# A change to a kernel

A Trainium2 kernel in raw Bass. Each change is traced through the code before it is run; then its result is given, and at the end why.

## The inputs

From the reference program:

~~~python
kernel_name = 'mk_seq_postln_d1_jaxref_r8_aa1f2b'
~~~

The reference program's inputs, by name, type and shape:

~~~text
L0_attn_x: float32 [1, 1024, 512]
L0_attn_Wq: float32 [512, 512]
L0_attn_Wkv: float32 [512, 256]
L0_attn_Wo: float32 [512, 512]
L0_attn_bo: float32 [512]
L0_ffn_gate_q: int32 [1792, 512]
L0_ffn_gate_absmax: float32 [14336]
L0_ffn_up_q: int32 [1792, 512]
L0_ffn_up_absmax: float32 [14336]
L0_ffn_down_q: int32 [512, 1792]
L0_ffn_down_absmax: float32 [14336]
~~~

## The kernel

This version passes the check below. Parts that the changes do not touch are left out, as marked.

~~~python
from contextlib import ExitStack
import numpy as np
import concourse.bass as bass
import concourse.mybir as mybir
F32, F32R, BF16, I32 = mybir.dt.float32, mybir.dt.float32r, mybir.dt.bfloat16, mybir.dt.int32
ALU, ACT, AX = mybir.AluOpType, mybir.ActivationFunctionType, mybir.AxisListType
P = 128
T, D, H, G = 1024, 512, 32, 8
HD = D // H
REP = H // G
KC = D // P
TT = T // P
HALF, NH = 512, T // 512
M = 1792
MT = M // P
BLOCK = 64
UNIT = 512
UNITS = 3 * MT
EPS = 1e-5
NEG = -3.0e38
SCALE = 1.0 / HD ** 0.5
Q_PART = (0, 0, 0, 1, 1, 2)
K_PART = (0, 1, 2, 0, 1, 0)
STACK = HD * len(Q_PART)
MROW = STACK
STACKM = STACK + 3
CODE = np.array([-1.0, -0.6961928009986877, -0.5250730514526367, -0.39491748809814453,
# ... lines 28 to 30 left out
ZERO_AT = 7
def hinges(side, starts):
    def fma(a, u, b):
        return np.float32(np.float64(a) * u + np.float64(b))
    def ulps(v, n):
        return (np.array([v], np.float32).view(np.int32) + np.int32(n)).view(np.float32)[0]
    want = {v: side * CODE[ZERO_AT + side * v] for v in range(1 + (8 if side > 0 else 7))}
    total, terms = {v: np.float32(0) for v in want}, []
    def search(v0):
        pts = [v for v in (v0, v0 + 1) if v in want]
        rest = [np.float64(want[v]) - np.float64(total[v]) for v in pts]
        slope = np.float32(rest[1] - rest[0] if len(pts) == 2 else 2 * rest[0])
        for da in sorted(range(-400, 401), key=abs):
            a = ulps(slope, da)
            for db in range(-3, 4):
                b = ulps(np.float32(rest[0] - np.float64(a) * v0), db) if v0 else np.float32(0)
                if (all(total[v] + max(fma(a, v, b), np.float32(0)) == want[v] for v in pts)
                        and all(fma(a, v, b) <= 0 for v in range(-8, v0))):
                    return a, b
        raise ValueError(v0)
# ... lines 51 to 56 left out
RIGHT, LEFT = hinges(1, (1, 3, 5, 7)), hinges(-1, (0, 2, 4, 6))
R0, R1, R2, R3, L1, L2, L3, L0 = range(8)
NLINE = 7
LINES = RIGHT + LEFT[1:]
SLOPE_L0 = LEFT[0][0]
LEAD = 8
MAX_TILES = [(i, kh, r) for i, kh in [(1, 0), (0, 0), (3, 0), (2, 0), (5, 1), (4, 1), (4, 0), (5, 0), (6, 0),
                                      (7, 0), (7, 1), (6, 1)] for r in range(REP)]
NMAX = len(MAX_TILES)
STEPS = [(qh, kt, pr) for qh in range(NH) for kt in range(4 * (qh + 1)) for pr in range(2)]
NST = len(STEPS)
NPV = NST // 2
EARLY_UNITS = 4
LOOP_UNITS = (2, 2, 1)
ATTN_UNITS = EARLY_UNITS + 2 * sum(LOOP_UNITS) + 4
NW = (UNITS - ATTN_UNITS) // 2
FREE = 1
def width(i, kh):
    return min(HALF, (i + 1) * P - kh * HALF)
def q_from(qh, kt):
    return max(qh * HALF, kt * P)
def build_program(nc, t):
    ctx = ExitStack()
    with ctx:
        base = (nc.sbuf_base + 63) // 64 * 64
        def at(name, kib, shape, dt):
            return nc.alloc_sbuf_tensor_at(name, shape, dt, offset=base + int(kib * 1024))
        xres = at("xres", 0, [P, TT, D], F32)
        ident_f = at("ident_f", 16, [P, P], F32)
# ... lines 86 to 88 left out
        row_max = at("row_max", 17.25, [P, 3, 32], F32)
# ... lines 90 to 97 left out
        codes = [at("codes_a", 46, [P, UNIT], I32), at("codes_b", 67, [P, UNIT], I32)]
        scales = [at("scales_a", 48, [P, UNIT], F32), at("scales_b", 69, [P, UNIT], F32)]
# ... lines 100 to 106 left out
        E = 115
# ... lines 108 to 121 left out
        neg_max = at("neg_max", E + 49, [32, 3, P], BF16)
        neg_max_f = at("neg_max_f", E + 49.75, [32, P], F32)
# ... lines 124 to 134 left out
        hid_hi = [at("hid_hi0", E, [P, MT, P], F32R), at("hid_hi1", E + 72, [P, MT, P], F32R)]
        hid_lo = [at("hid_lo0", E + 7, [P, MT, P], F32R), at("hid_lo1", E + 79, [P, MT, P], F32R)]
        ps = nc.alloc_psum_tensor("ps", [P, 8, HALF], F32)
        B_MAX, B_CTX, B_TR = 4, 6, 7
        def sem(name):
            return ctx.enter_context(nc.semaphore(name))
        def sems(*names):
            return [sem(n) for n in names]
# ... lines 143 to 146 left out
        bo_added, proj, v_proj, v_ready, v_staged = sems("bo_added", "proj", "v_proj", "v_ready", "v_staged")
# ... lines 148 to 150 left out
        max_scores, max_done, max_all, max_T = sems("max_scores", "max_done", "max_all", "max_T")
        nm_h, nm_r, nm_m, nm_all, mrow_in = sems("nm_h", "nm_r", "nm_m", "nm_all", "mrow_in")
        st_ready, exp_done, pv_done, ctx_evac = sems("st_ready", "exp_done", "pv_done", "ctx_evac")
# ... lines 154 to 156 left out
        codes_in = [sem(f"codes_in{b}") for b in range(2)]
        scales_in = [sem(f"scales_in{b}") for b in range(2)]
        u_ready, line_ready, right_sum, left_pool, left_dve = sems("u_ready", "line_ready", "right_sum", "left_pool", "left_dve")
        dq_l0, dq_code, dq_w = sems("dq_l0", "dq_code", "dq_w")
        gu_hi_s, gu_lo_s = sems("gu_hi_s", "gu_lo_s")
        attn_out, ln_y, ln_st, ln_ag, ln_sd, ln_rs, ln_b, ln_x = sems(
            "attn_out", "ln_y", "ln_st", "ln_ag", "ln_sd", "ln_rs", "ln_b", "ln_x")
# ... lines 164 to 167 left out
        KQ = [("k", 0, 0), ("k", 0, 1)] + [("q", mt, hf) for mt in range(KC) for hf in range(NH)]
        NKQ = len(KQ)
        EARLY_MAX = 6
        def unit_slot(n):
            if isinstance(n, int) and n >= MT:
                return hid[:, (n - MT) // 2, (n - MT) % 2 * UNIT:((n - MT) % 2 + 1) * UNIT]
            return w_down[:, bass.ds(n, 1), :].rearrange("p a n -> p (a n)")
        def window_slot(j, which):
            return hid[:, bass.ds(j + (ATTN_UNITS - MT) // 2, 1), which * UNIT:(which + 1) * UNIT].rearrange(
                "p a n -> p (a n)")
        @block.sync
        def _(sp):
            def load_stack(buf, g):
                for blk, part in enumerate(Q_PART):
                    sp.dma_start(q_stack[buf][HD * blk:HD * (blk + 1), :],
                                 t["q_scr"][part, bass.ds(g * REP * HD, REP * HD), :].rearrange(
                                     "(d r) t -> d (r t)", r=REP)).then_inc(stack_in[buf], 16)
                for blk, part in enumerate(K_PART):
                    sp.dma_start(k_stack[buf][HD * blk:HD * (blk + 1), :],
                                 t["k_scr"][part, bass.ds(g * HD, HD), :]).then_inc(stack_in[buf], 16)
            def mrows(buf, g):
                sp.wait_ge(nm_all, g + 1)
                for c in range(3):
                    sp.dma_start(q_stack[buf][MROW + c:MROW + c + 1, :].rearrange("a (n q) -> a n q", q=P),
                                 neg_max[:, c, :]).then_inc(mrow_in, 16)
            def store_ctx(g, hf):
                sp.wait_ge(ctx_evac, NH * g + hf + 1 + FREE)
                sp.dma_start(t["ctx_scr"][bass.ds(g, 1), :, hf * HALF:(hf + 1) * HALF].rearrange("a p n -> (a p) n"),
                             ctx_raw[:, hf, :]).then_inc(ctx_stored[hf], 16)
            scr = t["ctx_scr"].rearrange("g (r two d) n -> (g r) two d n", two=2, d=HD)
            def load_ctx(ch):
                for hf in range(NH):
                    sp.wait_ge(ctx_stored[hf], 16 * (2 * (ch + 1) + FREE))
                heads = slice(2 * REP * ch, 2 * REP * (ch + 1))
                if ch:
                    sp.wait_ge(rsum_stored, 16 * ch)
                sp.dma_start(sums[:], scr[heads, 1, 0, :].rearrange("h (a b) -> h a b", a=HD)).then_inc(sums_in, 16)
                if ch:
                    sp.wait_ge(ctx_mul, ch)
                sp.dma_start(ctx_in[:], scr[heads, 0, :, :]).then_inc(ctx_loaded, 16)
                sp.wait_ge(sums_inv, ch + 1)
                sp.dma_start(t["rsum_scr"][ch, :, :].rearrange("h (a b) -> h a b", a=HD), sums[:]).then_inc(rsum_stored, 16)
                sp.wait_ge(rsum_stored, 16 * (ch + 1))
                if ch:
                    sp.wait_ge(ctx_lo_s, ch)
                sp.dma_start(rsum_in[:], t["rsum_scr"][ch, :, :].unsqueeze(1).to_broadcast([2 * REP, HD, T])).then_inc(rsum_loaded, 16)
            for kc in range(KC):
                sp.dma_start(xT_raw[:, kc, :], t["xT"][kc * P:(kc + 1) * P, :]).then_inc(xT_in[kc], 16)
                sp.dma_start(w_raw[:, kc, :], t["w_qkv"][kc * P:(kc + 1) * P, :]).then_inc(w_in[kc], 16)
            for e, (which, mt, hf) in enumerate(KQ):
                sp.wait_ge(parts, e + 1)
                dst = t["k_scr"] if which == "k" else t["q_scr"]
                sp.dma_start(dst[:, mt * P:(mt + 1) * P, hf * HALF:(hf + 1) * HALF].rearrange("c p t -> p c t"),
# ... lines 221 to 224 left out
                    sp.wait_ge(x_lo_s, KC)
                    sp.wait_ge(w_lo_s, KC)
                    load_stack(0, 0)
                if e == 7:
                    load_stack(1, 1)
                    sp.dma_start(xres[:], t["x"].rearrange("(n p) d -> p n d", p=P)).then_inc(xres_in, 16)
                    sp.dma_start(bo_all[:], t["bo"].rearrange("(a n) -> a n", a=1).to_broadcast([P, D])).then_inc(bo_in, 16)
            sp.wait_ge(proj, NKQ)
            sp.dma_start(wo_raw[:], t["wo"].rearrange("(c p) n -> p c n", p=P)).then_inc(wo_in, 16)
            for b in range(2):
                sp.wait_ge(parts_stored[b], 16 * NKQ // 2)
            mrows(0, 0)
            def group(g, c):
                sp.wait_ge(st_ready, NST * g + 1)
                load_stack((c + 2) % 3, g + 2)
                store_ctx(g, 0)
                mrows((c + 1) % 3, g + 1)
                store_ctx(g, 1)
            with sp.Fori(0, 2) as it:
                for c in range(3):
                    group(it * 3 + c, c)
            load_ctx(0)
            store_ctx(6, 0)
            load_ctx(1)
            mrows(1, 7)
            store_ctx(6, 1)
            load_ctx(2)
            store_ctx(7, 0)
            store_ctx(7, 1)
            load_ctx(3)
            with sp.Fori(0, TT) as tt:
                sp.wait_ge(ln_x, TT + tt + 1)
                sp.dma_start(t["out"][bass.ds(tt * P, P), :],
                             xres[:, bass.ds(tt, 1), :].rearrange("p a d -> p (a d)")).then_inc(out_s, 16)
            sp.wait_ge(out_s, 16 * TT)
        @block.gpsimd
        def _(pool):
# ... lines 262 to 271 left out
            N_CONSTS = 12
            def right_add(n, i, buf=0):
                pool.wait_ge(line_ready, n * NLINE + i + 2)
                if i:
                    pool.wait_ge(right_sum, n * 3 + i)
                pool.tensor_tensor(lines[buf][:, R0, :], lines[buf][:, R0, :], lines[buf][:, R1 + i, :],
                                   ALU.add).then_inc(right_sum, 1)
            def weight(n, out, buf, k):
                pool.wait_ge(dq_code, n + 1)
                pool.wait_ge(scales_in[buf], 16 * (k + 1))
                pool.tensor_tensor(out, lines[buf][:, L0, :], scales[buf][:], ALU.mult).then_inc(dq_w, 1)
            def unit(n, out):
                L = lines[0]
                for i in range(3):
                    right_add(n, i)
                pool.wait_ge(dq_l0, n + 1)
                for i, src in enumerate((L1, L2, L3)):
                    pool.wait_ge(line_ready, n * NLINE + i + 5)
                    if i:
                        pool.wait_ge(left_pool, n * 3 + i)
                    pool.tensor_tensor(L[:, L0, :], L[:, L0, :], L[:, src, :], ALU.add).then_inc(left_pool, 1)
                pool.wait_ge(right_sum, n * 3 + 3)
                pool.wait_ge(left_pool, n * 3 + 3)
                pool.tensor_tensor(L[:, L0, :], L[:, R0, :], L[:, L0, :], ALU.subtract).then_inc(dq_code, 1)
                weight(n, out, 0, n)
            def stage_v(buf, g):
                pool.tensor_copy(v_ones[buf][:, :, 0:HD], v_all[:, :, bass.ds(g * HD, HD)]).then_inc(v_staged, 1)
# ... lines 299 to 307 left out
            def group(g, c, n, count):
                pool.wait_ge(pv_done, NPV * g + 1)
                stage_v((c + 1) % 3, g + 1)
                for k in range(count):
                    unit(n + k, unit_slot(n + k))
# ... lines 313 to 317 left out
            for n in (ATTN_UNITS - 2, ATTN_UNITS - 1):
                unit(n, unit_slot(n))
            pool.wait_ge(attn_out, TT)
            with pool.Fori(0, NW) as j:
                n = 2 * j + ATTN_UNITS
# ... lines 323 to 328 left out
                weight(n + 1, window_slot(j, 1), 1, j)
        @block.scalar
        def _(act):
            def load_codes(n, buf=0):
                act.dma_start(codes[buf][:], t["codes"][bass.ds(n, 1), :, :].rearrange("a p n -> (a p) n")).then_inc(codes_in[buf], 16)
            def load_scales(n, buf=0):
                act.dma_start(scales[buf][:], t["scales"][bass.ds(n, 1), :, :].rearrange("a b n -> (a b) n").unsqueeze(1)
                              .to_broadcast([2, BLOCK, UNIT])).then_inc(scales_in[buf], 16)
            def line_pass(n, k, buf=0, prev=1, ahead=1):
                if k == 0:
                    act.wait_ge(u_ready, n + 1)
                    if prev:
                        act.wait_ge(dq_w, n + 1 - prev)
                    load_scales(n, buf)
                    if ahead:
                        load_codes(n + ahead, buf)
                a, b = LINES[k]
                act.activation(lines[buf][:, k, :], us[buf][:], ACT.Relu, bias=b, scale=a).then_inc(line_ready, 1)
            def unit(n, buf=0, prev=1, ahead=1):
                for k in range(NLINE):
                    line_pass(n, k, buf, prev, ahead)
            act.sem_inc(ctx_evac, FREE)
            for hf in range(NH):
                act.sem_inc(ctx_stored[hf], 16 * FREE)
            load_codes(0)
            for kc in range(KC):
                act.wait_ge(xT_in[kc], 16)
                act.activation(xT_hi[:, kc, :], xT_raw[:, kc, :], ACT.Copy).then_inc(x_hi_s, 1)
                act.wait_ge(w_in[kc], 16)
                act.activation(w_hi[:, kc, :], w_raw[:, kc, :], ACT.Copy).then_inc(w_hi_s, 1)
            for e in range(NKQ):
                act.wait_ge(proj, e + 1)
                if e >= 2:
                    act.wait_ge(parts_stored[e % 2], 16 * (e // 2))
                act.activation(qk_parts[:, e % 2, 0, :], ps[:, e % 4, :], ACT.Copy).then_inc(part_h, 1)
                if e == 3:
                    unit(0, prev=0)
                    for hf in range(NH):
                        act.wait_ge(v_proj, hf + 1)
                        act.activation(v_all[:, 4 * hf:4 * hf + 4, :], ps[:, 6 + hf, :], ACT.Copy).then_inc(v_ready, 1)
                if e == 7:
                    unit(1)
            unit(2)
            act.wait_ge(wo_in, 16)
            act.activation(wo_hi[:], wo_raw[:], ACT.Copy).then_inc(wo_hi_s, 1)
            unit(3)
            def evac(g, hf):
                act.wait_ge(pv_done, NPV * g + (4 if hf == 0 else NPV))
                act.wait_ge(ctx_stored[hf], 16 * (g + FREE))
                act.activation(ctx_raw[:, hf, :], ps[:, B_CTX, :], ACT.Copy).then_inc(ctx_evac, 1)
            def split_ctx(ch):
                act.wait_ge(ctx_mul, ch + 1)
                act.activation(ctx_hi[:, ch, :], rsum_in[:], ACT.Copy).then_inc(ctx_hi_s, 1)
            def group(g, n, count, chunks=()):
                at_step = [5 + i for i in range(NLINE)] + [17 + i for i in range(NLINE)]
                for s, (qh, kt, pr) in enumerate(STEPS):
                    w = (qh + 1) * HALF - q_from(qh, kt)
                    act.wait_ge(st_ready, NST * g + s + 1)
                    if s >= 4:
                        act.wait_ge(pv_done, NPV * g + (s - 4) // 2 + 1)
                    act.activation(probs[:, s % 4, :, 0:w], ps[:, 2 * (s % 2):2 * (s % 2) + 2, 0:w], ACT.Exp,
                                   scale=SCALE).then_inc(exp_done, 1)
                    if s == 9:
                        evac(g, 0)
                    if s in at_step and at_step.index(s) < NLINE * count:
                        k = at_step.index(s)
                        line_pass(n + k // NLINE, k % NLINE)
                    for ch, step in chunks:
                        if s == step:
                            split_ctx(ch)
                evac(g, 1)
# ... lines 400 to 405 left out
            def std(n, slot):
                act.wait_ge(ln_ag, n + 1)
                act.activation(ln_std[:, slot, :], ln_mv[:, slot, 1:2], ACT.Sqrt, bias=eps[:]).then_inc(ln_sd, 1)
            def normalise(n, tt, slot):
                act.wait_ge(ln_b, n + 1)
                x_tt = xres[:, bass.ds(tt, 1), :].rearrange("p a d -> p (a d)")
                act.activation(x_tt, x_tt, ACT.Identity, bias=ln_nb[:, slot, :], scale=ln_rstd[:, slot, :]).then_inc(ln_x, 1)
            for tt in range(TT + 2):
# ... lines 414 to 417 left out
                if tt >= 2:
                    act.wait_ge(x1T_ps, tt - 1)
                    act.activation(x1T_hi[:, :, (tt - 2) * P:(tt - 1) * P],
                                   ps[:, tt - 2, :].rearrange("p (c n) -> p c n", c=KC), ACT.Copy).then_inc(x1T_hi_s, 1)
            load_codes(ATTN_UNITS + 1, 1)
            def silu(j, par):
                act.wait_ge(gate_up, 2 * j + 1)
                act.activation(hid[:, bass.ds(j, 1), :].rearrange("p a n -> p (a n)"),
                               ps[:, 4 * par:4 * par + 2, :].rearrange("p a n -> p (a n)"), ACT.Silu).then_inc(silu_s, 1)
            def window(j, par, first=False, ahead=2):
                n = 2 * j + ATTN_UNITS
                unit(n, 0, 1 if first else 2, ahead)
                if not first:
                    act.wait_ge(gu_lo_s, j)
                    silu(j - 1, 1 - par)
                unit(n + 1, 1, 0 if first else 2, ahead)
            window(0, 0, first=True)
            with act.Fori(1, NW - 2, 2) as j:
                window(j, 1)
                window(j + 1, 0)
            window(NW - 1, 1, ahead=0)
            for j in range(NW - 1, MT):
                act.wait_ge(gu_lo_s, j + 1)
                silu(j, j % 2)
                if j == NW - 1:
                    act.wait_ge(dq_w, UNITS)
                half = MT // 2 * (j - NW + 1)
                for i in range(half, min(half + MT // 2, MT)):
                    act.activation(wd_hi[:, i, :], w_down[:, i, :], ACT.Copy).then_inc(wd_hi_s, 1)
            def split_hidden(tt, par):
                act.activation(hid_hi[par][:], hid[:, :, bass.ds(tt * P, P)], ACT.Copy).then_inc(hh_s, 1)
            def out_tile(tt, par, more=True):
                if more:
                    act.wait_ge(down, tt + 1)
                    split_hidden(tt + 2, par)
                std(tt + TT, par)
                normalise(tt + TT, tt, par)
# ... lines 455 to 463 left out
        def _(dve):
            def u_of(n, buf, k, prev):
                dve.wait_ge(codes_in[buf], 16 * (k + 1))
                if prev:
                    dve.wait_ge(line_ready, (n + 1 - prev) * NLINE)
                    dve.wait_ge(dq_l0, n + 1 - prev)
                dve.tensor_scalar(us[buf][:], codes[buf][:], float(-ZERO_AT), None, ALU.add).then_inc(u_ready, 1)
            def first_left(n, buf, prev):
                dve.wait_ge(u_ready, n + 1)
                if prev:
                    dve.wait_ge(dq_w, n + 1 - prev)
                dve.tensor_scalar(lines[buf][:, L0, :], us[buf][:], SLOPE_L0, 0.0, ALU.mult, ALU.max).then_inc(dq_l0, 1)
            def make_u(n, prev=1):
                u_of(n, 0, n, prev)
                first_left(n, 0, prev)
            for b in range(3):
                dve.memset(k_stack[b][MROW:STACKM, :], 1.0).then_inc(k_ones, 1)
            for kc in range(KC):
                dve.wait_ge(x_hi_s, kc + 1)
                dve.tensor_tensor(xT_lo[:, kc, :], xT_raw[:, kc, :], xT_hi[:, kc, :].bitcast(F32), ALU.subtract).then_inc(x_lo_s, 1)
                dve.wait_ge(w_hi_s, kc + 1)
                dve.tensor_tensor(w_lo[:, kc, :], w_raw[:, kc, :], w_hi[:, kc, :].bitcast(F32), ALU.subtract).then_inc(w_lo_s, 1)
            make_u(0, prev=0)
            def evac_parts(e):
                dve.wait_ge(part_h, e + 1)
                if e >= 1:
                    dve.wait_ge(parts, e)
                dve.tensor_tensor(resid[:], ps[:, e % 4, :], qk_parts[:, e % 2, 0, :], ALU.subtract).then_inc(part_r, 1)
                dve.wait_ge(part_r, e + 1)
                dve.tensor_copy(qk_parts[:, e % 2, 1, :], resid[:]).then_inc(part_m, 1)
                dve.wait_ge(part_m, e + 1)
                dve.tensor_tensor(qk_parts[:, e % 2, 2, :], resid[:], qk_parts[:, e % 2, 1, :], ALU.subtract).then_inc(parts, 1)
            def reduce(idx, k, buf):
                i, kh, r = MAX_TILES[k]
                n = width(i, kh)
                dve.wait_ge(max_scores, idx + 1)
                dst = row_max[:, buf, r * TT + i:r * TT + i + 1] if kh == 0 else row_max_hi[:, r, i - 4:i - 3]
                dve.reduce_max(dst, ps[:, B_MAX + k % 2, 0:n], AX.X).then_inc(max_done, 1)
            def combine(g, buf):
                dve.wait_ge(max_done, NMAX * g + NMAX)
                v = row_max[:, buf, :].rearrange("p (r i) -> p r i", r=REP)[:, :, 4:8]
                dve.tensor_tensor(v, v, row_max_hi[:], ALU.max).then_inc(max_all, 1)
            def negate(g, first=False):
                dve.wait_ge(max_T, g + 1)
                if not first:
                    dve.wait_ge(mrow_in, 48 * g)
                tr = ps[0:32, B_TR, 0:P]
                dve.tensor_scalar(neg_max[:, 0, :], tr, -1.0, None, ALU.mult).then_inc(nm_h, 1)
                dve.wait_ge(nm_h, g + 1)
                dve.scalar_tensor_tensor(neg_max_f[:], tr, -1.0, neg_max[:, 0, :], ALU.mult, ALU.subtract).then_inc(nm_r, 1)
                dve.wait_ge(nm_r, g + 1)
                dve.tensor_copy(neg_max[:, 1, :], neg_max_f[:]).then_inc(nm_m, 1)
                dve.wait_ge(nm_m, g + 1)
                dve.tensor_tensor(neg_max[:, 2, :], neg_max_f[:], neg_max[:, 1, :], ALU.subtract).then_inc(nm_all, 1)
            early = 0
            for e in range(NKQ):
# ... lines 520 to 532 left out
            dve.wait_ge(wo_hi_s, 1)
            dve.tensor_tensor(wo_lo[:], wo_raw[:], wo_hi[:].bitcast(F32), ALU.subtract).then_inc(wo_lo_s, 1)
            for k in range(LEAD):
                reduce(NMAX + k, k, 1)
            make_u(3)
            def invert_sums(ch):
                dve.wait_ge(sums_in, 16 * (ch + 1))
                dve.reciprocal(sums[:], sums[:]).then_inc(sums_inv, 1)
            def scale_ctx(ch):
                dve.wait_ge(ctx_loaded, 16 * (ch + 1))
                dve.wait_ge(rsum_loaded, 16 * (ch + 1))
                dve.tensor_tensor(rsum_in[:], ctx_in[:], rsum_in[:], ALU.mult).then_inc(ctx_mul, 1)
            def ctx_low(ch):
                dve.wait_ge(ctx_hi_s, ch + 1)
                dve.tensor_tensor(ctx_lo[:, ch, :], rsum_in[:], ctx_hi[:, ch, :].bitcast(F32), ALU.subtract).then_inc(ctx_lo_s, 1)
            def group(g, c, n, units, count=NMAX, before={}):
                for s in range(count):
                    k = (LEAD + s) % NMAX
                    if s in before:
                        before[s]()
                    if s == 9:
                        make_u(n)
                    if s == 31 and units == 2:
                        make_u(n + 1)
                    if s == 0:
                        dve.wait_ge(max_all, g + 1)
                    reduce(NMAX * (g + 1) + LEAD + s, k, (c + 1 + (LEAD + s) // NMAX) % 3)
                    if s == NMAX - LEAD - 1:
                        combine(g + 1, (c + 1) % 3)
                    if s == NMAX - LEAD + 1:
                        negate(g + 1)
                if count == NMAX - LEAD:
                    negate(g + 1)
# ... lines 566 to 577 left out
            def split_gate_up(j, par):
                slot = hid[:, bass.ds(j, 1), :].rearrange("p a n -> p (a n)")
                dve.wait_ge(dq_w, 2 * j + MT + 2)
                dve.tensor_copy(gu_hi[:, par, :], slot).then_inc(gu_hi_s, 1)
                dve.wait_ge(gu_hi_s, j + 1)
                dve.tensor_tensor(gu_lo[:, par, :], slot, gu_hi[:, par, :].bitcast(F32), ALU.subtract).then_inc(gu_lo_s, 1)
# ... lines 584 to 589 left out
            def ln_front(n, tt, src, slot):
                x_tt = xres[:, bass.ds(tt, 1), :].rearrange("p a d -> p (a d)")
                dve.tensor_tensor(x_tt, src, x_tt, ALU.add).then_inc(ln_y, 1)
                dve.wait_ge(ln_y, n + 1)
                dve.bn_stats(ln_stats[:, slot % 2, :], x_tt).then_inc(ln_st, 1)
                dve.wait_ge(ln_st, n + 1)
                dve.bn_aggr(ln_mv[:, slot, :], ln_stats[:, slot % 2, :]).then_inc(ln_ag, 1)
            def ln_back(n, slot):
                dve.wait_ge(ln_sd, n + 1)
                dve.reciprocal(ln_rstd[:, slot, :], ln_std[:, slot, :]).then_inc(ln_rs, 1)
                dve.wait_ge(ln_rs, n + 1)
                dve.scalar_tensor_tensor(ln_nb[:, slot, :], ln_mv[:, slot, 0:1], -1.0, ln_rstd[:, slot, :],
                                         ALU.mult, ALU.mult).then_inc(ln_b, 1)
# ... lines 603 to 616 left out
            def hidden_product(j, par):
                dve.wait_ge(gate_up, 2 * j + 2)
                dve.wait_ge(silu_s, j + 1)
                slot = hid[:, bass.ds(j, 1), :].rearrange("p a n -> p (a n)")
                dve.tensor_tensor(slot, slot, ps[:, 4 * par + 2:4 * par + 4, :].rearrange("p a n -> p (a n)"),
                                  ALU.mult).then_inc(hid_s, 1)
            def left_sum(n, buf, i, done):
                dve.wait_ge(line_ready, n * NLINE + i + 5)
                if i:
                    dve.wait_ge(left_dve, done + i)
                else:
                    dve.wait_ge(dq_l0, n + 1)
                dve.tensor_tensor(lines[buf][:, L0, :], lines[buf][:, L0, :], lines[buf][:, L1 + i, :],
                                  ALU.add).then_inc(left_dve, 1)
            def code_of(n, buf, done):
                dve.wait_ge(left_dve, done + 3)
                dve.wait_ge(right_sum, n * 3 + 3)
                dve.tensor_tensor(lines[buf][:, L0, :], lines[buf][:, R0, :], lines[buf][:, L0, :],
                                  ALU.subtract).then_inc(dq_code, 1)
            def window(j, par, first=False):
                n, prev = 2 * j + ATTN_UNITS, 1 if first else 2
                u_of(n, 0, j + ATTN_UNITS, prev)
                first_left(n, 0, prev)
                u_of(n + 1, 1, j, 0 if first else prev)
                if not first:
                    hidden_product(j - 1, 1 - par)
                first_left(n + 1, 1, 0 if first else prev)
                for which in range(2):
                    for i in range(3):
                        left_sum(n + which, which, i, 6 * j + 3 * which)
                    code_of(n + which, which, 6 * j + 3 * which)
                    if which == 0 and not first:
                        split_gate_up(j + 1, 1 - par)
# ... lines 650 to 658 left out
            def down_low(j):
                dve.wait_ge(wd_hi_s, j + 1)
                dve.tensor_tensor(wd_lo[:, j, :], w_down[:, j, :], wd_hi[:, j, :].bitcast(F32), ALU.subtract).then_inc(wd_lo_s, 1)
            def hidden_low(tt, par):
                dve.wait_ge(hh_s, tt + 1)
                dve.tensor_tensor(hid_lo[par][:], hid[:, :, bass.ds(tt * P, P)], hid_hi[par][:].bitcast(F32),
                                  ALU.subtract).then_inc(hl_s, 1)
            for j in range(2):
                down_low(j)
# ... lines 668 to 671 left out
            def out_tile(tt, par, more=True):
                dve.wait_ge(down, tt + 1)
                dve.wait_ge(ln_x, tt + TT - 1)
                ln_front(tt + TT, tt, ps[:, par, :], par)
                if more:
                    hidden_low(tt + 2, par)
                ln_back(tt + TT, par)
# ... lines 679 to 681 left out
        def _(pe):
            def three_pass(out, a_hi, a_lo, b_hi, b_lo, chunks, start=True, stop=True):
                mm, n, at_ = None, 3 * len(chunks), 0
                for c in chunks:
                    for a, b in ((a_hi, b_hi), (a_hi, b_lo), (a_lo, b_hi)):
                        mm = pe.matmul(out, a(c), b(c), start=start and at_ == 0, stop=stop and at_ == n - 1)
                        at_ += 1
                return mm
            def max_tile(idx, k, buf, free=True):
                i, kh, r = MAX_TILES[k]
                n = width(i, kh)
                bank = B_MAX + k % 2
                diag = n < HALF or (i + 1) * P == (kh + 1) * HALF
                if free:
                    pe.wait_ge(max_done, idx - 1)
                mm = pe.matmul(ps[:, bank, 0:n], q_stack[buf][0:STACK, r * T + i * P:r * T + (i + 1) * P],
                               k_stack[buf][0:STACK, kh * HALF:kh * HALF + n], start=True, stop=not diag)
                if diag:
                    mm = pe.matmul(ps[:, bank, n - P:n], ident_b[:], mask_q[:], start=False, stop=True)
                mm.then_inc(max_scores, 1)
            def project(e, chunks):
                which, mt, hf = KQ[e]
                col = 4 * P if which == "k" else mt * P
                return three_pass(ps[:, e % 4, :], lambda c: w_hi[:, c, col:col + P], lambda c: w_lo[:, c, col:col + P],
                                  lambda c: xT_hi[:, c, hf * HALF:(hf + 1) * HALF],
                                  lambda c: xT_lo[:, c, hf * HALF:(hf + 1) * HALF], chunks,
                                  start=chunks[0] == 0, stop=chunks[-1] == KC - 1)
# ... lines 709 to 723 left out
            for e in range(4, NKQ):
                pe.wait_ge(part_r, e - 3)
                if e < NKQ - 4:
                    project(e, range(KC)).then_inc(proj, 1)
                    continue
                if e == NKQ - 4:
                    pe.wait_ge(consts, 12)
                    pe.wait_ge(k_ones, 3)
                for half in range(2):
                    mm = project(e, range(2 * half, 2 * half + 2))
                    if half == 1:
                        mm.then_inc(proj, 1)
                    if e == NKQ - 4 and half == 0:
                        pe.wait_ge(stack_in[0], 192)
                    for _ in range(EARLY_MAX // 2):
                        max_tile(early, early, 0, free=early >= 2)
                        early += 1
            def transpose_max(g, buf, first=False):
                pe.wait_ge(max_all, g + 1)
                if not first:
                    pe.wait_ge(nm_all, g)
                pe.transpose(ps[0:32, B_TR, 0:P], row_max[:, buf, :], ident_f[:]).then_inc(max_T, 1)
            def score_step(g, s, buf):
                qh, kt, pr = STEPS[s]
                q0 = q_from(qh, kt)
                n = (qh + 1) * HALF - q0
                diag = q0 == kt * P
                if s >= 2:
                    pe.wait_ge(exp_done, NST * g + s - 1)
                for a in range(2):
                    r = 2 * pr + a
                    bank = 2 * (s % 2) + a
                    mm = pe.matmul(ps[:, bank, 0:n], k_stack[buf][0:STACKM, kt * P:(kt + 1) * P],
                                   q_stack[buf][0:STACKM, r * T + q0:r * T + q0 + n], start=True, stop=not diag)
                    if diag:
                        mm = pe.matmul(ps[:, bank, 0:P], ident_b[:], mask_k[:], start=False, stop=True)
                mm.then_inc(st_ready, 1)
            def pv(g, m, buf):
                qh, kt, _ = STEPS[2 * m]
                off = q_from(qh, kt) - qh * HALF
                n = HALF - off
                pe.wait_ge(exp_done, NST * g + 2 * m + 2)
                if m == 0:
                    pe.wait_ge(ctx_evac, NH * g + FREE)
                if m == 4:
                    pe.wait_ge(ctx_evac, NH * g + 1 + FREE)
                for r in range(REP):
                    s = 2 * m + r // 2
                    mm = pe.matmul(ps[32 * r:32 * r + 32, B_CTX, off:HALF], v_ones[buf][:, kt, :],
                                   probs[:, s % 4, r % 2, 0:n], start=kt == 0, stop=kt == 4 * (qh + 1) - 1)
                mm.then_inc(pv_done, 1)
            pe.wait_ge(v_ready, 2)
            for k in range(early, NMAX):
                max_tile(k, k, 0)
            pe.wait_ge(part_r, NKQ)
            pe.wait_ge(stack_in[1], 192)
            for k in range(LEAD):
                max_tile(NMAX + k, k, 1)
                if k == 1:
                    transpose_max(0, 0, first=True)
            def group(g, it, c, count=NMAX):
                pe.wait_ge(mrow_in, 48 * (g + 1))
                pe.wait_ge(v_staged, g + 1)
                for s in range(NST):
                    score_step(g, s, c)
                    for k in (2 * s, 2 * s + 1):
                        if k >= count:
                            continue
                        if k == NMAX - LEAD:
                            pe.wait_ge(stack_in[(c + 2) % 3], 192 * (it + (c + 2) // 3 + 1))
                        max_tile(NMAX * (g + 1) + LEAD + k, (LEAD + k) % NMAX, (c + 1 + (LEAD + k) // NMAX) % 3)
                        if k == NMAX - LEAD + 1 or (k == count - 1 and count == NMAX - LEAD):
                            transpose_max(g + 1, (c + 1) % 3)
                    if s >= 2 and s % 2 == 0:
                        pv(g, s // 2 - 1, c)
                pv(g, NPV - 1, c)
            with pe.Fori(0, 2) as it:
                for c in range(3):
                    group(it * 3 + c, it, c)
            group(6, 2, 0, count=NMAX - LEAD)
            group(7, 2, 1, count=0)
            def wo_tile(tt, chunks):
                return three_pass(ps[:, tt, :], lambda c: ctx_hi[:, c, tt * P:(tt + 1) * P],
                                  lambda c: ctx_lo[:, c, tt * P:(tt + 1) * P], lambda c: wo_hi[:, c, :],
                                  lambda c: wo_lo[:, c, :], chunks, start=chunks[0] == 0, stop=chunks[-1] == KC - 1)
            def x1_transpose(tt):
                pe.wait_ge(ln_x, tt + 1)
                for c in range(KC):
                    mm = pe.transpose(ps[:, tt, c * P:(c + 1) * P], xres[:, tt, c * P:(c + 1) * P], ident_f[:])
                mm.then_inc(x1T_ps, 1)
            pe.wait_ge(wo_lo_s, 1)
            pe.wait_ge(ctx_lo_s, KC - 1)
            pe.wait_ge(exp_done, NST * G)
            pe.wait_ge(max_done, NMAX * G)
            pe.wait_ge(nm_all, G)
            for tt in range(TT):
                if tt == B_CTX:
                    pe.wait_ge(ctx_evac, NH * G + FREE)
                wo_tile(tt, range(KC - 1))
            pe.wait_ge(ctx_lo_s, KC)
            for tt in range(TT):
                wo_tile(tt, range(KC - 1, KC)).then_inc(attn_out, 1)
            def gate_or_up(par, which, hf):
                return three_pass(ps[:, 4 * par + 2 * which + hf, :],
                                  lambda c: gu_hi[:, par, which * UNIT + c * P:which * UNIT + (c + 1) * P],
                                  lambda c: gu_lo[:, par, which * UNIT + c * P:which * UNIT + (c + 1) * P],
                                  lambda c: x1T_hi[:, c, hf * HALF:(hf + 1) * HALF],
                                  lambda c: x1T_lo[:, c, hf * HALF:(hf + 1) * HALF], range(KC))
# ... lines 832 to 862 left out
def kernel(L0_attn_x, L0_attn_Wq, L0_attn_Wkv, L0_attn_Wo, L0_attn_bo, L0_ffn_gate_q, L0_ffn_gate_absmax,
# ... lines 864 to 869 left out
    def wide(q):
        return np.asarray(q).reshape(MT, P, KC, P).transpose(0, 3, 2, 1).reshape(MT, P, UNIT)
    def wide_scale(a):
        return np.asarray(a).reshape(MT, P, KC, 2).transpose(0, 3, 2, 1).reshape(MT, 2, UNIT)
# ... lines 874 to 884 left out
    t = {k: nc.dram_tensor(k, list(v.shape), mybir.dt.from_np(v.dtype), kind="ExternalInput").ap()
         for k, v in arrays.items()}
    t["q_scr"] = nc.dram_tensor("q_scr", [3, D, T], BF16, kind="Internal").ap()
    t["k_scr"] = nc.dram_tensor("k_scr", [3, P, T], BF16, kind="Internal").ap()
    t["ctx_scr"] = nc.dram_tensor("ctx_scr", [G, P, T], F32, kind="Internal").ap()
    t["rsum_scr"] = nc.dram_tensor("rsum_scr", [KC, 2 * REP, T], F32, kind="Internal").ap()
    t["out"] = nc.dram_tensor("out", [T, D], F32, kind="ExternalOutput").ap()
# ... lines 892 to 895 left out
~~~

## The check

Each version is built for the chip and then run in the instruction-level simulator with its race detector on. The run must end, and the outputs must be finite and agree with the reference within bounds. A version can fail by a data race, a semaphore race, a deadlock, NaN or inf, wrong values, a read of memory that it has not written, or a refusal by the build. The simulator fills memory that was never written with NaN and refuses most reads of bytes that still belong to an earlier tile.

## Change 1, to the kernel above

~~~diff
--- before.py
+++ after.py
@@ -59,13 +59,14 @@
 NLINE = 7
 LINES = RIGHT + LEFT[1:]
 SLOPE_L0 = LEFT[0][0]
-LEAD = 8
+LEAD = 12
 MAX_TILES = [(i, kh, r) for i, kh in [(1, 0), (0, 0), (3, 0), (2, 0), (5, 1), (4, 1), (4, 0), (5, 0), (6, 0),
                                       (7, 0), (7, 1), (6, 1)] for r in range(REP)]
 NMAX = len(MAX_TILES)
 STEPS = [(qh, kt, pr) for qh in range(NH) for kt in range(4 * (qh + 1)) for pr in range(2)]
 NST = len(STEPS)
 NPV = NST // 2
+TR_STEP = 18
 EARLY_UNITS = 4
 LOOP_UNITS = (2, 2, 1)
 ATTN_UNITS = EARLY_UNITS + 2 * sum(LOOP_UNITS) + 4
@@ -135,7 +136,8 @@
         hid_hi = [at("hid_hi0", E, [P, MT, P], F32R), at("hid_hi1", E + 72, [P, MT, P], F32R)]
         hid_lo = [at("hid_lo0", E + 7, [P, MT, P], F32R), at("hid_lo1", E + 79, [P, MT, P], F32R)]
         ps = nc.alloc_psum_tensor("ps", [P, 8, HALF], F32)
-        B_MAX, B_CTX, B_TR = 4, 6, 7
+        B_MAX, B_CTX = (4, 5, 7), 6
+        maxima_T = ps[0:32, 1, HALF - P:HALF]
         def sem(name):
             return ctx.enter_context(nc.semaphore(name))
         def sems(*names):
@@ -177,6 +179,15 @@
                 "p a n -> p (a n)")
         @block.sync
         def _(sp):
+            def load_codes(n, buf=0, step=1):
+                if step:
+                    sp.wait_ge(u_ready, n - step + 1)
+                sp.dma_start(codes[buf][:], t["codes"][bass.ds(n, 1), :, :].rearrange("a p n -> (a p) n")).then_inc(codes_in[buf], 16)
+            def load_scales(n, buf=0, step=1):
+                if step:
+                    sp.wait_ge(dq_w, n - step + 1)
+                sp.dma_start(scales[buf][:], t["scales"][bass.ds(n, 1), :, :].rearrange("a b n -> (a b) n").unsqueeze(1)
+                             .to_broadcast([2, BLOCK, UNIT])).then_inc(scales_in[buf], 16)
             def load_stack(buf, g):
                 for blk, part in enumerate(Q_PART):
                     sp.dma_start(q_stack[buf][HD * blk:HD * (blk + 1), :],
@@ -214,6 +225,8 @@
             for kc in range(KC):
                 sp.dma_start(xT_raw[:, kc, :], t["xT"][kc * P:(kc + 1) * P, :]).then_inc(xT_in[kc], 16)
                 sp.dma_start(w_raw[:, kc, :], t["w_qkv"][kc * P:(kc + 1) * P, :]).then_inc(w_in[kc], 16)
+            load_codes(0, step=0)
+            load_scales(0, step=0)
             for e, (which, mt, hf) in enumerate(KQ):
                 sp.wait_ge(parts, e + 1)
                 dst = t["k_scr"] if which == "k" else t["q_scr"]
@@ -225,33 +238,64 @@
                     sp.wait_ge(x_lo_s, KC)
                     sp.wait_ge(w_lo_s, KC)
                     load_stack(0, 0)
+                if e == 5:
+                    load_codes(1)
+                if e == 6:
+                    load_scales(1)
                 if e == 7:
                     load_stack(1, 1)
                     sp.dma_start(xres[:], t["x"].rearrange("(n p) d -> p n d", p=P)).then_inc(xres_in, 16)
                     sp.dma_start(bo_all[:], t["bo"].rearrange("(a n) -> a n", a=1).to_broadcast([P, D])).then_inc(bo_in, 16)
+            load_codes(2)
             sp.wait_ge(proj, NKQ)
             sp.dma_start(wo_raw[:], t["wo"].rearrange("(c p) n -> p c n", p=P)).then_inc(wo_in, 16)
             for b in range(2):
                 sp.wait_ge(parts_stored[b], 16 * NKQ // 2)
+            load_scales(2)
+            load_codes(3)
             mrows(0, 0)
-            def group(g, c):
+            load_scales(3)
+            load_codes(4)
+            def group(g, c, n, units):
                 sp.wait_ge(st_ready, NST * g + 1)
                 load_stack((c + 2) % 3, g + 2)
+                load_scales(n)
+                load_codes(n + 1)
                 store_ctx(g, 0)
+                if units == 2:
+                    load_scales(n + 1)
+                    load_codes(n + 2)
                 mrows((c + 1) % 3, g + 1)
                 store_ctx(g, 1)
             with sp.Fori(0, 2) as it:
                 for c in range(3):
-                    group(it * 3 + c, c)
+                    group(it * 3 + c, c, it * sum(LOOP_UNITS) + EARLY_UNITS + sum(LOOP_UNITS[:c]), LOOP_UNITS[c])
+            n = ATTN_UNITS - 4
             load_ctx(0)
+            load_scales(n)
+            load_codes(n + 1)
             store_ctx(6, 0)
+            load_scales(n + 1)
             load_ctx(1)
+            load_codes(n + 2)
             mrows(1, 7)
             store_ctx(6, 1)
             load_ctx(2)
+            load_scales(n + 2)
+            load_codes(n + 3)
             store_ctx(7, 0)
+            load_scales(n + 3)
             store_ctx(7, 1)
             load_ctx(3)
+            load_codes(n + 4)
+            load_scales(n + 4)
+            sp.wait_ge(attn_out, TT)
+            load_codes(n + 5, 1, step=0)
+            load_scales(n + 5, 1, step=0)
+            with sp.Fori(0, NW - 1) as j:
+                for which in range(2):
+                    load_codes(2 * j + ATTN_UNITS + 2 + which, which, step=2)
+                    load_scales(2 * j + ATTN_UNITS + 2 + which, which, step=2)
             with sp.Fori(0, TT) as tt:
                 sp.wait_ge(ln_x, TT + tt + 1)
                 sp.dma_start(t["out"][bass.ds(tt * P, P), :],
@@ -329,28 +373,19 @@
                 weight(n + 1, window_slot(j, 1), 1, j)
         @block.scalar
         def _(act):
-            def load_codes(n, buf=0):
-                act.dma_start(codes[buf][:], t["codes"][bass.ds(n, 1), :, :].rearrange("a p n -> (a p) n")).then_inc(codes_in[buf], 16)
-            def load_scales(n, buf=0):
-                act.dma_start(scales[buf][:], t["scales"][bass.ds(n, 1), :, :].rearrange("a b n -> (a b) n").unsqueeze(1)
-                              .to_broadcast([2, BLOCK, UNIT])).then_inc(scales_in[buf], 16)
-            def line_pass(n, k, buf=0, prev=1, ahead=1):
+            def line_pass(n, k, buf=0, prev=1):
                 if k == 0:
                     act.wait_ge(u_ready, n + 1)
                     if prev:
                         act.wait_ge(dq_w, n + 1 - prev)
-                    load_scales(n, buf)
-                    if ahead:
-                        load_codes(n + ahead, buf)
                 a, b = LINES[k]
                 act.activation(lines[buf][:, k, :], us[buf][:], ACT.Relu, bias=b, scale=a).then_inc(line_ready, 1)
-            def unit(n, buf=0, prev=1, ahead=1):
+            def unit(n, buf=0, prev=1):
                 for k in range(NLINE):
-                    line_pass(n, k, buf, prev, ahead)
+                    line_pass(n, k, buf, prev)
             act.sem_inc(ctx_evac, FREE)
             for hf in range(NH):
                 act.sem_inc(ctx_stored[hf], 16 * FREE)
-            load_codes(0)
             for kc in range(KC):
                 act.wait_ge(xT_in[kc], 16)
                 act.activation(xT_hi[:, kc, :], xT_raw[:, kc, :], ACT.Copy).then_inc(x_hi_s, 1)
@@ -362,10 +397,10 @@
                     act.wait_ge(parts_stored[e % 2], 16 * (e // 2))
                 act.activation(qk_parts[:, e % 2, 0, :], ps[:, e % 4, :], ACT.Copy).then_inc(part_h, 1)
                 if e == 3:
-                    unit(0, prev=0)
                     for hf in range(NH):
                         act.wait_ge(v_proj, hf + 1)
                         act.activation(v_all[:, 4 * hf:4 * hf + 4, :], ps[:, 6 + hf, :], ACT.Copy).then_inc(v_ready, 1)
+                    unit(0, prev=0)
                 if e == 7:
                     unit(1)
             unit(2)
@@ -419,23 +454,22 @@
                     act.wait_ge(x1T_ps, tt - 1)
                     act.activation(x1T_hi[:, :, (tt - 2) * P:(tt - 1) * P],
                                    ps[:, tt - 2, :].rearrange("p (c n) -> p c n", c=KC), ACT.Copy).then_inc(x1T_hi_s, 1)
-            load_codes(ATTN_UNITS + 1, 1)
             def silu(j, par):
                 act.wait_ge(gate_up, 2 * j + 1)
                 act.activation(hid[:, bass.ds(j, 1), :].rearrange("p a n -> p (a n)"),
                                ps[:, 4 * par:4 * par + 2, :].rearrange("p a n -> p (a n)"), ACT.Silu).then_inc(silu_s, 1)
-            def window(j, par, first=False, ahead=2):
+            def window(j, par, first=False):
                 n = 2 * j + ATTN_UNITS
-                unit(n, 0, 1 if first else 2, ahead)
+                unit(n, 0, 1 if first else 2)
                 if not first:
                     act.wait_ge(gu_lo_s, j)
                     silu(j - 1, 1 - par)
-                unit(n + 1, 1, 0 if first else 2, ahead)
+                unit(n + 1, 1, 0 if first else 2)
             window(0, 0, first=True)
             with act.Fori(1, NW - 2, 2) as j:
                 window(j, 1)
                 window(j + 1, 0)
-            window(NW - 1, 1, ahead=0)
+            window(NW - 1, 1)
             for j in range(NW - 1, MT):
                 act.wait_ge(gu_lo_s, j + 1)
                 silu(j, j % 2)
@@ -498,7 +532,7 @@
                 n = width(i, kh)
                 dve.wait_ge(max_scores, idx + 1)
                 dst = row_max[:, buf, r * TT + i:r * TT + i + 1] if kh == 0 else row_max_hi[:, r, i - 4:i - 3]
-                dve.reduce_max(dst, ps[:, B_MAX + k % 2, 0:n], AX.X).then_inc(max_done, 1)
+                dve.reduce_max(dst, ps[:, B_MAX[k % 3], 0:n], AX.X).then_inc(max_done, 1)
             def combine(g, buf):
                 dve.wait_ge(max_done, NMAX * g + NMAX)
                 v = row_max[:, buf, :].rearrange("p (r i) -> p r i", r=REP)[:, :, 4:8]
@@ -507,10 +541,9 @@
                 dve.wait_ge(max_T, g + 1)
                 if not first:
                     dve.wait_ge(mrow_in, 48 * g)
-                tr = ps[0:32, B_TR, 0:P]
-                dve.tensor_scalar(neg_max[:, 0, :], tr, -1.0, None, ALU.mult).then_inc(nm_h, 1)
+                dve.tensor_scalar(neg_max[:, 0, :], maxima_T, -1.0, None, ALU.mult).then_inc(nm_h, 1)
                 dve.wait_ge(nm_h, g + 1)
-                dve.scalar_tensor_tensor(neg_max_f[:], tr, -1.0, neg_max[:, 0, :], ALU.mult, ALU.subtract).then_inc(nm_r, 1)
+                dve.scalar_tensor_tensor(neg_max_f[:], maxima_T, -1.0, neg_max[:, 0, :], ALU.mult, ALU.subtract).then_inc(nm_r, 1)
                 dve.wait_ge(nm_r, g + 1)
                 dve.tensor_copy(neg_max[:, 1, :], neg_max_f[:]).then_inc(nm_m, 1)
                 dve.wait_ge(nm_m, g + 1)
@@ -640,8 +673,9 @@
                 u_of(n + 1, 1, j, 0 if first else prev)
                 if not first:
                     hidden_product(j - 1, 1 - par)
-                first_left(n + 1, 1, 0 if first else prev)
                 for which in range(2):
+                    if which:
+                        first_left(n + 1, 1, 0 if first else prev)
                     for i in range(3):
                         left_sum(n + which, which, i, 6 * j + 3 * which)
                     code_of(n + which, which, 6 * j + 3 * which)
@@ -690,10 +724,10 @@
             def max_tile(idx, k, buf, free=True):
                 i, kh, r = MAX_TILES[k]
                 n = width(i, kh)
-                bank = B_MAX + k % 2
+                bank = B_MAX[k % 3]
                 diag = n < HALF or (i + 1) * P == (kh + 1) * HALF
                 if free:
-                    pe.wait_ge(max_done, idx - 1)
+                    pe.wait_ge(max_done, idx - 2)
                 mm = pe.matmul(ps[:, bank, 0:n], q_stack[buf][0:STACK, r * T + i * P:r * T + (i + 1) * P],
                                k_stack[buf][0:STACK, kh * HALF:kh * HALF + n], start=True, stop=not diag)
                 if diag:
@@ -727,6 +761,7 @@
                     project(e, range(KC)).then_inc(proj, 1)
                     continue
                 if e == NKQ - 4:
+                    pe.wait_ge(v_ready, NH)
                     pe.wait_ge(consts, 12)
                     pe.wait_ge(k_ones, 3)
                 for half in range(2):
@@ -736,19 +771,19 @@
                     if e == NKQ - 4 and half == 0:
                         pe.wait_ge(stack_in[0], 192)
                     for _ in range(EARLY_MAX // 2):
-                        max_tile(early, early, 0, free=early >= 2)
+                        max_tile(early, early, 0, free=early >= 3)
                         early += 1
             def transpose_max(g, buf, first=False):
                 pe.wait_ge(max_all, g + 1)
                 if not first:
                     pe.wait_ge(nm_all, g)
-                pe.transpose(ps[0:32, B_TR, 0:P], row_max[:, buf, :], ident_f[:]).then_inc(max_T, 1)
-            def score_step(g, s, buf):
+                pe.transpose(maxima_T, row_max[:, buf, :], ident_f[:]).then_inc(max_T, 1)
+            def score_step(g, s, buf, first=False):
                 qh, kt, pr = STEPS[s]
                 q0 = q_from(qh, kt)
                 n = (qh + 1) * HALF - q0
                 diag = q0 == kt * P
-                if s >= 2:
+                if s >= 2 or not first:
                     pe.wait_ge(exp_done, NST * g + s - 1)
                 for a in range(2):
                     r = 2 * pr + a
@@ -772,7 +807,6 @@
                     mm = pe.matmul(ps[32 * r:32 * r + 32, B_CTX, off:HALF], v_ones[buf][:, kt, :],
                                    probs[:, s % 4, r % 2, 0:n], start=kt == 0, stop=kt == 4 * (qh + 1) - 1)
                 mm.then_inc(pv_done, 1)
-            pe.wait_ge(v_ready, 2)
             for k in range(early, NMAX):
                 max_tile(k, k, 0)
             pe.wait_ge(part_r, NKQ)
@@ -781,27 +815,34 @@
                 max_tile(NMAX + k, k, 1)
                 if k == 1:
                     transpose_max(0, 0, first=True)
-            def group(g, it, c, count=NMAX):
+            def first_steps(g, c, first=False):
                 pe.wait_ge(mrow_in, 48 * (g + 1))
+                for s in range(2):
+                    score_step(g, s, c, first)
+            def group(g, it, c, count=NMAX, last=False):
                 pe.wait_ge(v_staged, g + 1)
                 for s in range(NST):
-                    score_step(g, s, c)
+                    if s >= 2:
+                        score_step(g, s, c)
                     for k in (2 * s, 2 * s + 1):
                         if k >= count:
                             continue
                         if k == NMAX - LEAD:
                             pe.wait_ge(stack_in[(c + 2) % 3], 192 * (it + (c + 2) // 3 + 1))
                         max_tile(NMAX * (g + 1) + LEAD + k, (LEAD + k) % NMAX, (c + 1 + (LEAD + k) // NMAX) % 3)
-                        if k == NMAX - LEAD + 1 or (k == count - 1 and count == NMAX - LEAD):
-                            transpose_max(g + 1, (c + 1) % 3)
-                    if s >= 2 and s % 2 == 0:
-                        pv(g, s // 2 - 1, c)
+                    if s == TR_STEP and count:
+                        transpose_max(g + 1, (c + 1) % 3)
+                    if s >= 3 and s % 2 == 1:
+                        pv(g, (s - 3) // 2, c)
+                if not last:
+                    first_steps(g + 1, (c + 1) % 3)
                 pv(g, NPV - 1, c)
+            first_steps(0, 0, first=True)
             with pe.Fori(0, 2) as it:
                 for c in range(3):
                     group(it * 3 + c, it, c)
             group(6, 2, 0, count=NMAX - LEAD)
-            group(7, 2, 1, count=0)
+            group(7, 2, 1, count=0, last=True)
             def wo_tile(tt, chunks):
                 return three_pass(ps[:, tt, :], lambda c: ctx_hi[:, c, tt * P:(tt + 1) * P],
                                   lambda c: ctx_lo[:, c, tt * P:(tt + 1) * P], lambda c: wo_hi[:, c, :],
~~~

### Trace

1. Diff, hunk by hunk.
 - Constants: `LEAD` 8 to 12; `TR_STEP = 18`.
 - PSUM: `B_MAX` becomes banks (4, 5, 7); `maxima_T = ps[0:32, 1, 384:512]` replaces bank 7.
 - SP gains `load_codes`/`load_scales` with waits on `u_ready` and `dq_w`. They are placed in prologue, groups, tail and a window loop; ACT loses them.
 - ACT: `unit(0)` moves behind the v evacuation.
 - DVE: max banks `k % 3`; `negate` reads `maxima_T`; `first_left(n + 1)` moves later in `window`.
 - PE: `max_done` wait `idx - 2`; `early >= 3`; `v_ready` wait moves to e == 6.
 - PE: transpose at s == 18; `first_steps(g + 1)` before the last `pv`; `pv` on odd steps.

2. Constants: MT = 14, UNITS = 42, ATTN_UNITS = 4 + 10 + 4 = 18, NW = 12, NST = 24, NPV = 12, NMAX = 48, NKQ = 10.

3. Do unit loads count out?
 - SP groups take n = 4, 6, 8, then 9, 11, 13. Scales 4..13 and codes 5..14 are issued once each.
 - The tail gives scales 14..18 and codes 15..18, then unit 19 in buffer 1. The loop j = 0..10 gives 20..41.
 - `codes_in[0]` therefore reaches 16*19 for j = 0, as `u_of(n, 0, j + ATTN_UNITS, prev)` wants.
 - A load of n waits `u_ready >= n` (or n - 1 with step 2), meaning the buffer's previous codes were consumed. `dq_w` does the same for scales. The consumer waited for the full earlier increment, so no two loads share an in-flight count.

4. Can SP block in a cycle inside group 0?
 - `load_scales(4)` needs weight(3), an early unit. `load_codes(5)` needs u(4), made at DVE s = 9 from codes already loaded.
 - `load_scales(5)` needs weight(4), whose lines are ACT steps 5..11. `load_codes(6)` needs u(5), DVE s = 31. `mrows` needs `nm_all`.
 - None of these needs `store_ctx(g, 1)` or the last `pv`.

5. Prologue: `load_codes(1)` follows `parts >= 6`. If DVE asked for u(1) before `evac_parts(5)` this would hang; the placement is in the omitted DVE lines 520-532. Likewise DVE group 6 now has count 36, not 40; whether a `before` key lies at 36 or above is in omitted lines 566-577. Neither is guessed at.

6. Max banks: 48 and 12 are both multiples of 3, so idx % 3 equals k % 3. Tile idx waits `max_done >= idx - 2`, that is, reduce idx - 3, the last reader of that bank. Bank 7 held the v projection; `pe.wait_ge(v_ready, NH)` at e == 6 precedes the first max tile.

7. `probs` under the early scores: pv(g, m) now runs at s = 2m + 3, so s = 23 runs m = 10 and m = 11 follows `first_steps`.
 - exp(g+1, 0) and exp(g+1, 1) fill slots 0 and 1, last read by m = 10, which PE issued earlier. The Trainium skill's TensorE page says matmuls start and complete in program order.
 - Slot 2 needs score step 2, issued behind pv(g, 11). ACT also waits in `evac(g, 1)`.
 - exp(23) needs `pv_done` for m = 9, at s = 21, so there is no cycle there.

8. Do early scores stall PE? `first_steps(g + 1)` waits `mrow_in >= 48*(g + 2)`. SP posts those after `nm_all`, which needs the transpose at s = 18 and DVE s = 37; PE has issued max tiles 36 and 37 before that transpose. For g = 6, SP reaches `mrows(1, 7)` after `load_ctx(1)`, which needs `ctx_lo_s >= 1`. ACT `split_ctx` runs at a group step under `chunks`; all 24 steps of group 6 need only pv up to m = 9. The chosen step numbers are omitted.

9. Stack reuse: `load_stack((c + 2) % 3, g + 2)` waits for score 0 of group g. That score still follows every score of g - 1 in PE order, so the overwritten buffer is finished with.

10. `maxima_T` bytes: step 18 is qh = 1, kt = 5, q0 = 640, n = 384, so it writes bank 1 columns 0..383. The transpose takes 384..511 of partitions 0..31. Step 16 wrote all 512 columns, and score 18 waited for exp(16). Steps 20 and 22 write 256 and 128 columns. Step 0 of the next group writes 512, but after `mrow_in`, hence after `negate`. By bytes the region is ordered. The transpose may clear written-bits in quadrant 0, but score groups there are closed and the next one uses `start=True`.

11. Bank 1 itself: is the transpose ordered against exp(18)?
 - PE: `score_step(g, 18)` ends in `mm.then_inc(st_ready, 1)`, then max tiles 36 and 37, then `pe.wait_ge(max_all, g + 2)` in effect (called with g + 1), `pe.wait_ge(nm_all, g + 1)` and `pe.transpose(maxima_T, ...)`.
 - ACT: exp(18) waits `st_ready` and reads `ps[:, 0:2, 0:384]`, banks 0 and 1, all four quadrants.
 - PE's latest `exp_done` wait is the one in score 18, value 24g + 17, which covers exp(16) only. `max_all` comes from DVE reductions, and max-tile waits look only at `max_done`.
 - Nothing makes the transpose wait for exp(18), so PE may write bank 1, quadrant 0 while ACT reads it.

12. The same for the readers: `negate` has DVE read bank 1 twice after `max_T`. exp(18) may still be reading. Score 20 waits only for exp(18), not for `nm_r`, and writes bank 1 columns 0..255. Thus DVE reading against PE writing is unordered too, in each of groups 0..6. The Trainium skill's PSUM page says two engines on one bank and quadrant at once collide even at disjoint columns, read against read included, and that guarding must be by bank × quadrant.

13. Does the first transpose escape? `transpose_max(0, 0, first=True)` comes after `part_r >= 10`, so projection 9 in bank 1 is evacuated, and `first_steps(0)` waits for `mrow_in`. That one is ordered.

14. Window: `first_left(n + 1)` now follows `code_of(n)`. `left_sum(n + 1, ...)` still waits `dq_l0 >= n + 2`, incremented just before it, and the next u in buffer 1 waits that count. `split_gate_up(j + 1)` ahead of it needs `dq_w >= 2j + 18`, which is weights before n. It closes.

15. Buffer 1 loads after `attn_out` are earlier than before. What shares offsets 67 to 71 KiB is in omitted lines; wo operands and attention buffers are finished at `attn_out`.

16. Weighing: counts, slots and waits hold wherever printed. The one clear break is bank 1, where the old private bank 7 for the transpose gave way to a bank that ACT reads and PE rewrites with no edge between. It is disjoint by bytes, so a byte-only detector would let it through; a detector that honours banks should report it first in group 0 at step 18. The forecast is a data race by PSUM bank conflict, with a pass as the alternative.

Verdict before the run: it fails with a data race (chance of passing: 36 in 100).

### Result

The version failed with a data race.

~~~text
PsumBankConflict: PSUM bank conflict (core 0): Activation READ(ps) and the earlier PE WRITE(ps) both use PSUM bank 1, partitions 0-31, and nothing orders them: the earlier instruction is PE instruction #474 and engine Activation is only synchronized with PE instructions through #469.
Prior Instruction I-4775 :  PE Matmult wait:S[nm_all]>=R[PE_tmp_4434] out=[dt.float32@ps_set+896:[[4096, 32], [1, 128]]] in=[dt.float32@ident_f_50_set:[[128, 128], [1, 128]], dt.float32@row_max_54_set+32:[[96, 128], [1, 32]]] start_tensor_calc=True stop_tensor_calc=True is_transpose=True tile_size=(128, 32) tile_position=(0, 0)  update:S[max_T]++1
Current Instruction I-1501 : ACT Activation wait:S[pv_done]>=R[Activation_tmp_1498] out=[dt.float32@probs_82_set+2048:[[4096, 128], [512, 2], [1, 384]]] in=[dt.float32@ps_set:[[4096, 128], [512, 2], [1, 384]], 0, 0.25, 0] func=ActivationFunctionType.Exp  update:S[exp_done]++1
~~~

## Trying a fix

Steps 11 and 12 found it: PE #474 is the transpose into `maxima_T` (offset 896: bank 1, column 384), and the Exp of width 384 is exp(18), reading banks 0 and 1. A max bank suits a repair: `max_all` already covers its reader, leaving only `nm_r` before tile 38.

~~~diff
--- before.py
+++ after.py
@@ -138,5 +138,5 @@
         ps = nc.alloc_psum_tensor("ps", [P, 8, HALF], F32)
         B_MAX, B_CTX = (4, 5, 7), 6
-        maxima_T = ps[0:32, 1, HALF - P:HALF]
+        maxima_T = (ps[0:32, B_MAX[2], 0:P], ps[0:32, 1, HALF - P:HALF])
         def sem(name):
             return ctx.enter_context(nc.semaphore(name))
@@ -542,7 +542,8 @@
                 if not first:
                     dve.wait_ge(mrow_in, 48 * g)
-                dve.tensor_scalar(neg_max[:, 0, :], maxima_T, -1.0, None, ALU.mult).then_inc(nm_h, 1)
+                tr = maxima_T[1 if first else 0]
+                dve.tensor_scalar(neg_max[:, 0, :], tr, -1.0, None, ALU.mult).then_inc(nm_h, 1)
                 dve.wait_ge(nm_h, g + 1)
-                dve.scalar_tensor_tensor(neg_max_f[:], maxima_T, -1.0, neg_max[:, 0, :], ALU.mult, ALU.subtract).then_inc(nm_r, 1)
+                dve.scalar_tensor_tensor(neg_max_f[:], tr, -1.0, neg_max[:, 0, :], ALU.mult, ALU.subtract).then_inc(nm_r, 1)
                 dve.wait_ge(nm_r, g + 1)
                 dve.tensor_copy(neg_max[:, 1, :], neg_max_f[:]).then_inc(nm_m, 1)
@@ -778,5 +779,5 @@
                 if not first:
                     pe.wait_ge(nm_all, g)
-                pe.transpose(maxima_T, row_max[:, buf, :], ident_f[:]).then_inc(max_T, 1)
+                pe.transpose(maxima_T[1 if first else 0], row_max[:, buf, :], ident_f[:]).then_inc(max_T, 1)
             def score_step(g, s, buf, first=False):
                 qh, kt, pr = STEPS[s]
@@ -830,4 +831,6 @@
                         if k == NMAX - LEAD:
                             pe.wait_ge(stack_in[(c + 2) % 3], 192 * (it + (c + 2) // 3 + 1))
+                        if k == NMAX - LEAD + 2:
+                            pe.wait_ge(nm_r, g + 2)
                         max_tile(NMAX * (g + 1) + LEAD + k, (LEAD + k) % NMAX, (c + 1 + (LEAD + k) // NMAX) % 3)
                     if s == TR_STEP and count:
~~~

Bank 7 is last read by reduce 35, which `max_all` covers. Tile 38 is its next writer and now waits for `nm_r`; `negate` follows reduce 37, so no cycle forms. Group 6 has no later tile, and the output products wait for `nm_all`. The first transpose stays in bank 1, assuming the left-out `negate(0)` likely passes `first=True`. Left-out hooks and the overlap of early buffer 1 loads could still hide a second fault. Chance of passing: 77 in 100.

The patched version passed the check.

The pass bears out the two orders used, `max_all` before the transpose and `nm_r` before tile 38; the patched version was not run on a chip. The patch cures the fault. It gives up bank 1 as the place of all but the first transpose, and tile 38 now waits for both reads in `negate`. That the left-out `negate(0)` passes `first=True` was a guess, and the correct values support it.

## Why change 1 failed

The rule is from the Trainium skill's PSUM page: two engines must be kept apart by bank × quadrant, whatever the columns. Before the change the transposed maxima had bank 7 to themselves during the groups, so no `exp_done` edge was needed.

A chip could be harmed too, whenever the two accesses overlap in time: the same page reports `PSUM_COLLISION`, with colliding reads returning wrong data.

The trace in hindsight. The forecast was right. Step 11 decided it, and step 10 rightly kept byte order apart from bank order.

Step 12's second fault, `negate` reading bank 1 while score 20 writes it, was not reported by any run. Score 20 follows tiles whose waits reach only the reduce of k = 36, before `negate`. The patched version does not have it, since the maxima of groups 1 to 7 left bank 1. The first ones stay there in the order that step 13 gives.

Steps 5, 8 and 15 rested on left-out lines. The patched version keeps those loads and counts and passed, so in the simulator those doubts are settled as harmless.

To carry over. When a PSUM result moves from a bank of its own into columns of a shared bank, check that semaphores, directly or through other waits, order every two accesses by different engines to that bank in the same quadrant, reads included. That the bytes are disjoint is not enough.
